# A change to a kernel

A Trainium2 kernel in raw Bass. Each change is traced through the code before it is run; then its result is given, and at the end why.

## The inputs

From the reference program:

~~~python
kernel_name = 'mk_early_fusion_embed_d1_tok_img768_r4_56ce98'
~~~

The reference program's inputs, by name, type and shape:

~~~text
x: float32 [8, 3, 96, 96]
x_txt: int32 [8, 128]
mask_BS_i1_0: int32 [8, 128]
L0_tok_conv_w: float32 [192, 3, 16, 16]
L0_tok_conv_b: float32 [192]
L0_tok_pos_table: float32 [1024, 192]
L0_txt_emb_word: float32 [8000, 192]
L0_txt_emb_pos: float32 [1024, 192]
L0_txt_emb_ln_s: float32 [192]
L0_txt_emb_ln_b: float32 [192]
L0_txt_Wq: float32 [4, 192, 192]
L0_txt_bq: float32 [4, 192]
L0_txt_Wk: float32 [4, 192, 192]
L0_txt_bk: float32 [4, 192]
L0_txt_Wv: float32 [4, 192, 192]
L0_txt_bv: float32 [4, 192]
L0_txt_Wo: float32 [4, 192, 192]
L0_txt_bo: float32 [4, 192]
L0_txt_ln1_s: float32 [4, 192]
L0_txt_ln1_b: float32 [4, 192]
L0_txt_W1: float32 [4, 192, 768]
L0_txt_b1: float32 [4, 768]
L0_txt_W2: float32 [4, 768, 192]
L0_txt_b2: float32 [4, 192]
L0_txt_ln2_s: float32 [4, 192]
L0_txt_ln2_b: float32 [4, 192]
L0_attn_w_q: float32 [192, 192]
L0_attn_w_k: float32 [192, 192]
L0_attn_w_v: float32 [192, 192]
L0_attn_w_o: float32 [192, 192]
L0_attn_b_o: float32 [192]
L0_ffn_in_weight: float32 [768, 192]
L0_ffn_in_bias: float32 [768]
L0_ffn_out_weight: float32 [768, 192]
~~~

## The kernel

This version passes the check below. Parts that the changes do not touch are left out, as marked.

~~~python
from contextlib import ExitStack
import numpy as np
import concourse.bass as bass
from concourse import mybir
F32 = mybir.dt.float32
F32R = mybir.dt.float32r
I32 = mybir.dt.int32
U32 = mybir.dt.uint32
ALU = mybir.AluOpType
ACT = mybir.ActivationFunctionType
AX_X = mybir.AxisListType.X
B, T, D, H, HD, L, FF = 8, 128, 192, 12, 16, 4, 768
# ... lines 13 to 15 left out
NH = N // 2
KT, KD = 2, 96
HG, R, PADH = 3, 4, 32
QKP = HG * R * PADH
FC = FF // 128
# ... lines 21 to 23 left out
PAIRS = B // 2
STEPS = L * PAIRS
W = 64
VA = HD + 1
SCALE = 0.25
MASKED = -1e30
# ... lines 30 to 36 stand in the diff
def program(nc, a_, out):
    ctx = ExitStack()
    with ctx:
# ... lines 40 to 47 left out
        ident = sb("ident", [128, 128])
# ... lines 49 to 52 left out
        wqkv = sb("wqkv", [KD + 1, KT, 2 * QKP + D])
        wo = sb("wo", [KD + 1, KT, D])
        w1 = sb("w1", [KD + 1, KT, FF])
# ... lines 56 to 60 left out
        jwo = sb("jwo", [KD + 1, KT, D])
        jw1 = sb("jw1", [KD + 1, KT, FF])
        jw2 = sb("jw2", [128, FC, D])
# ... lines 64 to 86 left out
        pair_in = sb("pair_in", [128, 2, D])
        hT = sb("hT", [KD + 1, KT, 2 * T])
# ... lines 89 to 124 left out
        qpad, kpad = (joint[:, (3 + 2 * i) * 2 * D:(5 + 2 * i) * 2 * D].rearrange("p (u h c d) -> p u h c d", u=2, h=H, c=2) for i in range(2))
        jva = sb("jva", [NH, 2, H, VA])
        jq_hi, jqT = (q_[:].rearrange("p g t -> p (g t)")[0:JR * PADH, 0:JG * 2 * NH].rearrange("p (g t) -> p g t", g=JG) for q_ in (q_hi, qT))
        jk_hi, jk_lo = (k_[:].rearrange("p g u r t -> p (g u r t)")[0:JR * PADH, 0:JG * JR * 2 * NH]
# ... lines 129 to 134 left out
        jatt = sb("jatt", [NH, 2, D])
        jaT = aT[:, :, 0:2 * NH]
        jz1 = sb("jz1", [NH, 2, D])
        jn1 = sb("jn1", [NH, 2, D])
        jx1T = h1T[:, :, 0:2 * NH]
        jf = f[:, :, 0:2 * NH]
# ... lines 141 to 146 stand in the diff
        s_words = sems("s_words_loaded", PAIRS)
        dma_w = {n: sem(f"s_dma_{n}") for n in ("wqkv", "wo", "ln1", "w1", "w2", "ln2")}
        ok_w = {n: sem(f"s_ok_{n}") for n in ("wqkv", "wo", "ln1", "w1", "w2", "ln2")}
# ... lines 150 to 158 left out
        s_pair_in, s_hT_ps, s_hT = sem("s_pair_in"), sem("s_hT_psum"), sem("s_hT")
        s_qk_ps, s_kh, s_qk = sem("s_qk_psum"), sem("s_qk_high"), sem("s_qk_split")
        def qk(s, hg):
            return HG * s + hg + 1
# ... lines 163 to 169 left out
        s_z = sems("s_z", 2)
# ... lines 171 to 173 left out
        s_up, s_gelu, s_down = sems("s_up_psum", 3), sems("s_gelu", 3), sem("s_down_psum")
# ... lines 175 to 182 left out
        s_stored = sem("s_result_stored")
        j_qdup, j_kdup, j_va = sem("j_q_doubled"), sem("j_k_doubled"), sem("j_values")
        j_qT_ps, j_kT_ps, j_qh, j_qT, j_kh, j_kl = (sem(f"j_{n}") for n in (
# ... lines 186 to 188 left out
        def half_of(b, c):
            return 2 * b + c + 1
        def nth(b, i):
            return JS * b + i + 1
        j_rden, j_att, j_aT_ps, j_aT, j_wo_ps = (sem(f"j_{n}") for n in ("rden", "att", "aT_ps", "aT", "wo_ps"))
        j_z1, j_st, j_mv, j_ve, j_rs, j_n1 = (sem(f"j_{n}") for n in ("z1", "stats", "mean_var", "var_eps", "rstd", "n1"))
        j_x1T_ps, j_x1T, j_down = (sem(f"j_{n}") for n in ("x1T_ps", "x1T", "down"))
        j_out = sem("j_out")
        j_up, j_gelu = sems("j_up", 2), sems("j_gelu", 2)
        block = ctx.enter_context(nc.Block())
        @block.sync
        def _(sp):
# ... lines 201 to 212 left out
            def load(name, l):
# ... lines 214 to 219 left out
                else:
                    dst = {"wqkv": wqkv, "wo": wo, "w1": w1}[name]
# ... lines 222 to 256 left out
            def load_heads(b):
                for j in range(3):
                    src = qkv_dram[j][bass.ds(b, 1), :].rearrange("o (h p c) -> p (o h) c", h=H, c=2 * HD)
                    sp.dma_start(raw[j].rearrange("p h u d -> p h (u d)"), src).then_inc(s_heads[j], 16)
# ... lines 261 to 266 left out
            sp.wait_ge(s_z[1], STEPS + 1)
            for i in range(3):
                sp.wait_ge(s_qkv_stored[i], 16)
            load_heads(0)
            store_qkv(2)
# ... lines 272 to 286 stand in the diff
            g = nc.gpsimd
            pool.wait_ge(s_rows, 1)
# ... lines 289 to 311 left out
            def stage(s):
                pool.wait_ge(s_hid, s + 1)
                if not isinstance(s, int) or s > 0:
                    pool.wait_ge(s_hT_ps, s)
                g.tensor_copy(pair_in[:], hid[:, bass.ds(s, 1), :, :].rearrange("p o u d -> p (o u) d")).then_inc(s_pair_in, 1)
            def rstd(which, done):
                pool.wait_ge(s_mv[which], done)
                g.tensor_tensor(ve[which][:], mv[which][:, :, 1], eps[:, 0, :], ALU.add).then_inc(s_ve[which], 1)
                pool.wait_ge(s_ve[which], done)
                g.tensor_tensor(rs[which][:], ve[which][:], neg_half[:, 0:2], ALU.pow).then_inc(s_rs[which], 1)
            def centre_steps(s, lo, hi):
                for i in range(lo, hi):
                    u, hg = i // HG, i % HG
                    pool.wait_ge(s_max, group(s, i))
                    m = mx[:, u, R * hg:R * hg + R].unsqueeze(2).to_broadcast([128, R, T])
                    g.tensor_tensor(ps[i][:], ps[i][:], m, ALU.subtract).then_inc(s_centred, 1)
            def with_bias(y):
                pool.wait_ge(s_h1, y + 1)
# ... lines 330 to 349 stand in the diff
                step(s, False, False)
            step(STEPS - 1, False, True)
            def x_rstd(p):
                for u in range(2):
                    pool.wait_ge(s_xmv[u], p + 1)
                    g.tensor_tensor(xve[u][:], xmv[u][:, :, 1], eps[0:NH, 1, :], ALU.add).then_inc(s_xve[u], 1)
# ... lines 356 to 397 left out
        def _(act):
            a = nc.scalar
            def qk_high(s, hg, first):
# ... lines 401 to 407 stand in the diff
                    i = a.activation(k_hi[rows_, hg, :, r, :], ps_[rows_, 2 * T:4 * T].rearrange("p (u t) -> p u t", u=2), ACT.Copy)
                i.then_inc(s_kh, 1)
            def values(s, first):
                act.wait_ge(s_v_ps, s + 1)
                if not first:
                    act.wait_ge(s_pv, group(s - 1, TS - 1))
                a.activation(va[:, :, :, 0:HD], M_BANK[0][:, 0:2 * D].rearrange("p (u h d) -> p u h d", u=2, h=H), ACT.Copy).then_inc(s_va, 1)
            def transposed_attention(y, first):
                act.wait_ge(s_aT_ps, y + 1)
# ... lines 417 to 428 stand in the diff
            def prob_T(s, i, first):
                act.wait_ge(s_pT_ps, group(s, i))
                if i >= 2:
                    act.wait_ge(s_pv, group(s, i - 2))
                elif not first:
# ... lines 434 to 465 stand in the diff
                step(s, False)
            step(STEPS - 1, False, last=True)
            transposed_attention(STEPS - 1, False)
            def qkv_out(p, first):
                for i in range(6):
                    act.wait_ge(s_qkv_ps, sixth(p, i))
                    if not first:
# ... lines 473 to 498 stand in the diff
                a.activation(jps[i % 4], jps[i % 4], ACT.Exp, scale=SCALE).then_inc(j_prob_s, 1)
            def j_prob_T(b, i, first):
                act.wait_ge(j_pT_ps, nth(b, i))
# ... lines 502 to 540 stand in the diff
            v.memset(ones_row[:], 1.0).then_inc(s_z[1], 1)
            v.memset(tick[:], 0.0).then_inc(j_out, 1)
            v.memset(va[:, :, :, HD:VA], 1.0)
            for t_ in (hT, aT, h1T):
# ... lines 545 to 547 left out
            v.tensor_scalar(ids_low[:], ids[:], 0, VOCAB, ALU.is_lt, ALU.mult).then_inc(s_ids_step, 1)
            dve.wait_ge(s_ids_step, 1)
            v.tensor_tensor(ids_up[:], ids[:], ids_low[:], ALU.add).then_inc(s_ids_step, 1)
# ... lines 551 to 555 left out
            for p in range(PAIRS):
# ... lines 557 to 575 left out
                v.tensor_tensor(hid[:, p, :, :], words[:, two, :], emb_ln[:, 1:2, :].to_broadcast([T, 2, D]), ALU.add).then_inc(s_hid, 1)
# ... lines 577 to 580 left out
            for c in range(2):
                dve.wait_ge(s_img_ps[c], 1)
                v.tensor_tensor(img[:, 2 * c:2 * c + 2, :], bank[c][0:IP, 0:2 * D].rearrange("p (c d) -> p c d", c=2),
                                img_pos[:].unsqueeze(1).to_broadcast([IP, 2, D]), ALU.add).then_inc(s_img[c], 1)
            def hT_copy(s, first):
# ... lines 586 to 594 stand in the diff
                    rows_ = slice(PADH * r, PADH * r + PADH)
                    i = v.tensor_tensor(k_lo[rows_, hg, :, r, :], ps_[rows_, 2 * T:4 * T].rearrange("p (u t) -> p u t", u=2),
                                        k_hi[rows_, hg, :, r, :].bitcast(F32), ALU.subtract)
                i.then_inc(s_qk, 1)
            def mask_and_max(s, i, first):
                u, hg = i // HG, i % HG
                dve.wait_ge(s_score, group(s, i))
                if not first:
                    dve.wait_ge(s_pT_ps, group(s - 1, i))
                m = mask[:, bass.ds(s, 1), u, :].to_broadcast([128, R, T])
# ... lines 605 to 613 stand in the diff
                v.tensor_tensor(den[:], o[:, :, :, HD], pad_sum[:], ALU.add).then_inc(s_norm[1], 1)
# ... lines 615 to 619 left out
                v.tensor_tensor(att[:].rearrange("p u (h d) -> p (u h) d", h=H),
                                O_BANK[:, 0:2 * H * VA].rearrange("p (u h d) -> p (u h) d", u=2, h=H)[:, :, 0:HD],
                                rden[:].rearrange("p u h -> p (u h)").unsqueeze(2).to_broadcast([128, 2 * H, HD]), ALU.mult).then_inc(s_att, 1)
# ... lines 623 to 654 left out
            def h1T_copy(y, first):
                dve.wait_ge(s_h1T_ps, y + 1)
                if not first:
                    dve.wait_ge(s_up[2], y)
                v.tensor_copy(h1T[0:KD, :, :], M_BANK[0][0:KD, :].rearrange("p (k t) -> p k t", k=KT)).then_inc(s_h1T, 1)
            def second_sum(y):
                dve.wait_ge(s_down, y + 1)
                dve.wait_ge(s_h1b, y + 1)
                residual_stats(1, y, M_BANK[2], h1b[:])
            def second_norm(y):
# ... lines 665 to 696 stand in the diff
                i.then_inc(s_xst[u], 1)
# ... lines 698 to 743 left out
            second_norm(STEPS - 1)
            with dve.Fori(1, PAIRS) as n:
                x_pair(n)
            def j_q_split(b):
# ... lines 748 to 759 stand in the diff
                dve.wait_ge(j_score, nth(b, i))
                s_ = S_BANK[i % 2][0:NH, 0:JR * 2 * NH].rearrange("p (r t) -> p r t", r=JR)
                v.tensor_reduce(jmx[:, i, :], s_, AX_X, ALU.max).then_inc(j_max, 1)
                dve.wait_ge(j_max, JS * b + i + 1)
                if i >= 4:
                    dve.wait_ge(j_pT_ps, nth(b, i - 4))
                elif not first:
                    dve.wait_ge(j_pT_ps, nth(b - 1, i + JS - 4))
                v.tensor_tensor(jps[i % 4], s_, jmx[:, i, :].unsqueeze(2).to_broadcast([NH, JR, 2 * NH]), ALU.subtract).then_inc(j_centred, 1)
            def j_normalise(b, first):
                dve.wait_ge(j_pv, JS * (b + 1))
# ... lines 771 to 773 left out
                if not first:
                    dve.wait_ge(j_aT_ps, b)
                v.tensor_tensor(jatt[:].rearrange("p u (h d) -> p (u h) d", h=H),
                                O_BANK[0:NH, 0:2 * H * VA].rearrange("p (u h d) -> p (u h) d", u=2, h=H)[:, :, 0:HD],
# ... lines 778 to 784 stand in the diff
                    i = v.bn_stats(xst[0][:, h, :], jz1[:, h, :])
# ... lines 786 to 791 left out
            def j_norm(y, first):
                dve.wait_ge(j_mv, y + 1)
                dve.wait_ge(j_rs, y + 1)
                if not first:
                    dve.wait_ge(j_x1T_ps, y)
                for h in range(2):
                    i = v.tensor_scalar(jn1[:, h, :], jz1[:, h, :], xmv[0][:, h, 0:1], xrs[0][:, h:h + 1], ALU.subtract, ALU.mult)
                i.then_inc(j_n1, 1)
            def j_x1T_copy(y, first):
# ... lines 801 to 823 stand in the diff
                    j_k_split(b + 1, 1)
# ... lines 825 to 830 stand in the diff
            j_centre(0, 0, True)
            j_step(0, True)
            j_step(1, False, second=True)
            with dve.Fori(2, B - 1) as b:
# ... lines 835 to 841 left out
        def _(pe):
# ... lines 843 to 854 left out
            def transposed(src, dst, n, done):
                for k in range(KT):
                    for u in range(2):
                        i = t.transpose(dst[0:KD, (2 * k + u) * n:(2 * k + u + 1) * n], src[:, u, k * KD:(k + 1) * KD], ident[0:n, 0:n])
# ... lines 859 to 885 stand in the diff
                                     wqkv[0:kdim(k), k, 2 * QKP:2 * QKP + D], start=(k == 0), stop=(k == 1))
                i.then_inc(s_v_ps, 1)
            def score(s, i, first):
                u, hg = i // HG, i % HG
                if u == 0:
                    pe.wait_ge(s_qk, qk(s, hg))
                if i >= 2:
                    pe.wait_ge(s_masked, group(s, i - 2))
                elif not first:
                    pe.wait_ge(s_masked, group(s - 1, i + TS - 2))
                for part, keys in enumerate((k_hi, k_lo)):
                    m = t.matmul(S_BANK[i % 2][:, :], qT[:, hg, u * T:(u + 1) * T], keys[:, hg, u, :, :].rearrange("p r t -> p (r t)"),
                                 start=(part == 0), stop=(part == 1))
                m.then_inc(s_score, 1)
            def transpose_probs(s, i):
                pe.wait_ge(s_prob, group(s, i))
                for r in range(R):
                    m = t.transpose(T_BANK[i % 2][:, r * T:(r + 1) * T], ps[i][:, r, :], ident[:])
                m.then_inc(s_pT_ps, 1)
            def weigh(s, i, first):
                u, hg = i // HG, i % HG
                if i == 0:
                    pe.wait_ge(s_va, s + 1)
                    if not first:
                        pe.wait_ge(s_att, s)
                pe.wait_ge(s_pT, group(s, i))
                for r in range(R):
                    h = R * hg + r
                    m = t.matmul(O_BANK[:, (u * H + h) * VA:(u * H + h + 1) * VA], pT[i % 2][:, r, :], va[:, u, h, :], start=True, stop=True)
                m.then_inc(s_pv, 1)
# ... lines 916 to 928 stand in the diff
                                     start=(k == 0), stop=(k == 1))
# ... lines 930 to 935 left out
            def mlp_up(y, c):
                if c == 0:
                    pe.wait_ge(s_h1T, y + 1)
                    pe.wait_ge(ok_w["w1"], y + 1)
# ... lines 940 to 946 stand in the diff
                for c in range(3):
                    pe.wait_ge(s_gelu[c], y + 1)
# ... lines 949 to 952 left out
                i.then_inc(s_down, 1)
            def step(s, first, last=False):
                y = None if first else s - 1
                project_v(s)
                score(s, 2, first)
# ... lines 958 to 994 stand in the diff
                project_qk(0, hg)
            score(0, 0, True)
            score(0, 1, True)
# ... lines 998 to 1001 left out
            def j_transpose(n, u, first):
                pe.wait_ge(s_xn[u], n + 1)
                if first:
                    pe.wait_ge(s_masked, group(STEPS - 1, TS - 2 + u))
# ... lines 1006 to 1034 left out
                    j_project(n, u, False)
            pe.wait_ge(s_qkv_sb, 6 * PAIRS)
# ... lines 1037 to 1086 stand in the diff
                g, half = i // 2, i % 2
                if i == 0:
                    pe.wait_ge(j_qT, half_of(b, 1))
                    pe.wait_ge(j_kl, half_of(b, 1))
                if i >= 2:
                    pe.wait_ge(j_centred, nth(b, i - 2))
                elif not first:
                    pe.wait_ge(j_centred, nth(b - 1, i + JS - 2))
# ... lines 1095 to 1098 left out
            def j_transpose_probs(b, i):
                pe.wait_ge(j_prob_s, nth(b, i))
                for r in range(JR):
                    for k in range(2):
                        m = t.transpose(T_BANK[i % 2][0:NH, (2 * r + k) * NH:(2 * r + k + 1) * NH], jps[i % 4][:, r, k * NH:(k + 1) * NH], ident[0:NH, 0:NH])
                m.then_inc(j_pT_ps, 1)
            def j_weigh(b, i, first):
                g, half = i // 2, i % 2
                if i == 0:
                    pe.wait_ge(j_va, b + 1)
# ... lines 1109 to 1111 left out
                for r in range(JR):
                    for k in range(2):
                        c = (half * H + JR * g + r) * VA
                        m = t.matmul(O_BANK[0:NH, c:c + VA], jpT[i % 2][:, r, k, :], jva[:, k, JR * g + r, :], start=(k == 0), stop=(k == 1))
                m.then_inc(j_pv, 1)
            def j_step(b, first, last=False):
                y = None if first else b - 1
# ... lines 1119 to 1144 stand in the diff
                j_step(b, False)
            j_step(B - 1, False, last=True)
# ... lines 1147 to 1153 stand in the diff
    from concourse.bass_utils import run_bass_kernel_spmd
    g = {k: np.asarray(v) for k, v in inputs.items()}
# ... lines 1156 to 1167 left out
    at = np.searchsorted(np.arange(1 / 32, 1, 1 / 32, dtype=np.float32), np.arange(0, 1 - 1e-6, 1 / side, dtype=np.float32), side="right")
# ... lines 1169 to 1181 left out
        "wqkv": np.stack([np.concatenate([tiles(heads(txt("Wq")[l]), heads(txt("bq")[l])), tiles(heads(txt("Wk")[l]), heads(txt("bk")[l])),
                                          tiles(txt("Wv")[l], txt("bv")[l])], 2) for l in range(L)]),
        "wo": np.stack([tiles(txt("Wo")[l], txt("bo")[l]) for l in range(L)]),
        "w1": np.stack([tiles(txt("W1")[l], txt("b1")[l]) for l in range(L)]),
# ... lines 1186 to 1190 left out
        "jwo": tiles(g["L0_attn_w_o"].T, g["L0_attn_b_o"]),
        "jw1": tiles(g["L0_ffn_in_weight"].T, g["L0_ffn_in_bias"]),
# ... lines 1193 to 1201 left out
~~~

## The check

Each version is built for the chip and then run in the instruction-level simulator with its race detector on. The run must end, and the outputs must be finite and agree with the reference within bounds. A version can fail by a data race, a semaphore race, a deadlock, NaN or inf, wrong values, a read of memory that it has not written, or a refusal by the build. The simulator fills memory that was never written with NaN and refuses most reads of bytes that still belong to an earlier tile.

## Change 1, to the kernel above

~~~diff
--- before.py
+++ after.py
@@ -30,7 +30,6 @@
 PADKEYS = W
 EPS_TXT, EPS_JOINT = 1e-12, 1e-5
 VOCAB = 8000
-J_GELU_AT = 3
 TS = 6
 JG, JR = 4, 3
 JS = 2 * JG
@@ -141,6 +140,8 @@
         jout = sb("jout", [NH, 2, D])
         bank = [ctx.enter_context(nc.psum_tensor(f"bank{i}", [128, 512], F32)) for i in range(8)]
         S_BANK, T_BANK, O_BANK, M_BANK = bank[0:2], bank[2:4], bank[4], bank[5:8]
+        UP_AT, QK_AT = (1, 0, 2), (1, 0, 1)
+        JUP_AT, JQ_AT, JK_AT = (1, 0), (2, 1), (0, 2)
         s_ids, s_embtab, s_mask, s_patches, s_conv, s_const = (sem(f"s_{n}_loaded") for n in (
             "ids", "embtab", "mask", "patches", "conv", "const"))
         s_jw = sem("s_joint_weights_loaded")
@@ -272,15 +273,19 @@
             store_qkv(3)
             for i in range(6):
                 sp.wait_ge(s_qkv_stored[i], 16 * PAIRS)
-            with sp.Fori(1, B) as b:
-                sp.wait_ge(j_qdup, b)
-                sp.wait_ge(j_kdup, b)
-                sp.wait_ge(j_va, b)
-                load_heads(b)
+            def next_heads(b):
+                sp.wait_ge(j_qdup, b + 1)
+                sp.wait_ge(j_kdup, b + 1)
+                sp.wait_ge(j_va, b + 1)
+                load_heads(b + 1)
+            next_heads(0)
+            with sp.Fori(1, B - 1) as b:
+                next_heads(b)
                 sp.wait_ge(j_out, b + 1)
                 sp.dma_start(out[bass.ds(b - 1, 1)].rearrange("o (p u) d -> p (o u) d", u=2), jout[:]).then_inc(s_stored, 16)
-            sp.wait_ge(j_out, B + 1)
-            sp.dma_start(out[B - 1].rearrange("(p u) d -> p u d", u=2), jout[:]).then_inc(s_stored, 16)
+            for b in range(B - 2, B):
+                sp.wait_ge(j_out, b + 2)
+                sp.dma_start(out[b].rearrange("(p u) d -> p u d", u=2), jout[:]).then_inc(s_stored, 16)
             sp.wait_ge(s_stored, 16 * B)
         @block.gpsimd
         def _(pool):
@@ -330,20 +335,23 @@
                 pool.wait_ge(ok_w["w2"], y + 1)
                 g.tensor_tensor(h1b[:], h1[:], b2[:].unsqueeze(1).to_broadcast([128, 2, D]), ALU.add).then_inc(s_h1b, 1)
             def step(s, first, last):
-                centre_steps(s, 2, 3)
+                centre_steps(s, 2, 4)
                 if not first:
                     rstd(0, s)
-                centre_steps(s, 3, 4)
+                centre_steps(s, 4, 5)
                 if not first:
                     with_bias(s - 1)
-                centre_steps(s, 4, TS)
-                if not last:
-                    stage(s + 1)
+                centre_steps(s, 5, TS)
+                if not last:
+                    centre_steps(s + 1, 0, 2)
                 if not first:
                     rstd(1, s)
-                if not last:
-                    centre_steps(s + 1, 0, 2)
+                if not last and not isinstance(s, int):
+                    stage(s + 2)
+                elif not last and s + 2 < STEPS:
+                    stage(s + 2)
             stage(0)
+            stage(1)
             centre_steps(0, 0, 2)
             step(0, True, False)
             with pool.Fori(1, STEPS - 1) as s:
@@ -401,7 +409,7 @@
                 act.wait_ge(s_qk_ps, qk(s, hg))
                 if not first:
                     act.wait_ge(s_score, group(s - 1, HG + hg))
-                ps_ = M_BANK[hg % 3]
+                ps_ = M_BANK[QK_AT[hg]]
                 a.activation(q_hi[:, hg, :], ps_[:, 0:2 * T], ACT.Copy)
                 for r in range(R):
                     rows_ = slice(PADH * r, PADH * r + PADH)
@@ -417,12 +425,11 @@
                 if not first:
                     act.wait_ge(s_wo_ps, y)
                 a.activation(aT[0:KD, :, :], M_BANK[1][0:KD, :].rearrange("p (k t) -> p k t", k=KT), ACT.Copy).then_inc(s_aT, 1)
-            def gelus(y, first):
-                for c in range(3):
-                    act.wait_ge(s_up[c], y + 1)
-                    if c == 0 and not first:
-                        act.wait_ge(s_down, y)
-                    a.activation(f[:, 2 * c:2 * c + 2, :], M_BANK[(1 + c) % 3][:, :].rearrange("p (c t) -> p c t", c=2), ACT.Gelu).then_inc(s_gelu[c], 1)
+            def gelu(y, c, first=False):
+                act.wait_ge(s_up[c], y + 1)
+                if c == 0 and not first:
+                    act.wait_ge(s_down, y)
+                a.activation(f[:, 2 * c:2 * c + 2, :], M_BANK[UP_AT[c]][:, :].rearrange("p (c t) -> p c t", c=2), ACT.Gelu).then_inc(s_gelu[c], 1)
             def prob(s, i):
                 act.wait_ge(s_centred, group(s, i))
                 a.activation(ps[i][:], ps[i][:], ACT.Exp, scale=SCALE).then_inc(s_prob, 1)
@@ -434,32 +441,39 @@
                     act.wait_ge(s_pv, group(s - 1, i + TS - 2))
                 a.activation(pT[i % 2][:], T_BANK[i % 2][:, :].rearrange("p (r t) -> p r t", r=R), ACT.Copy).then_inc(s_pT, 1)
             def step(s, first, second=False, last=False):
-                prob(s, 0)
                 values(s, first)
-                prob(s, 1)
                 if not first:
                     transposed_attention(s - 1, second)
                 prob_T(s, 0, first)
+                prob_T(s, 1, first)
                 prob(s, 2)
-                prob_T(s, 1, first)
+                prob_T(s, 2, first)
                 prob(s, 3)
-                prob_T(s, 2, first)
+                prob_T(s, 3, first)
                 prob(s, 4)
-                prob_T(s, 3, first)
                 prob(s, 5)
                 if not first:
-                    gelus(s - 1, second)
+                    gelu(s - 1, 0, second)
                 prob_T(s, 4, first)
                 if not last:
                     qk_high(s + 1, 0, False)
+                if not first:
+                    gelu(s - 1, 1)
                 prob_T(s, 5, first)
                 if not last:
                     qk_high(s + 1, 1, False)
+                if not first:
+                    gelu(s - 1, 2)
+                if not last:
                     qk_high(s + 1, 2, False)
+                    prob(s + 1, 0)
+                    prob(s + 1, 1)
             act.wait_ge(s_vset, 1)
             act.wait_ge(s_pset, 1)
             for hg in range(HG):
                 qk_high(0, hg, True)
+            prob(0, 0)
+            prob(0, 1)
             step(0, True)
             step(1, False, second=True)
             with act.Fori(2, STEPS - 1) as s:
@@ -473,26 +487,27 @@
                         act.wait_ge(s_qkv_stored[i], 16 * p)
                     a.activation(qkv[i][:], bank[2 + i % 3][0:NH, 0:2 * D].rearrange("p (h d) -> p h d", h=2), ACT.Copy).then_inc(s_qkv_sb, 1)
             qkv_out(0, True)
-            gelus(STEPS - 1, False)
+            for c in range(3):
+                gelu(STEPS - 1, c)
             with act.Fori(1, PAIRS) as p:
                 qkv_out(p, False)
             def j_transposed_attention(y, first):
                 act.wait_ge(j_aT_ps, y + 1)
                 if not first:
                     act.wait_ge(j_wo_ps, y)
-                a.activation(jaT[0:KD, :, :], M_BANK[1][0:KD, 0:4 * NH].rearrange("p (k t) -> p k t", k=KT), ACT.Copy).then_inc(j_aT, 1)
+                a.activation(jaT[0:KD, :, :], M_BANK[2][0:KD, 0:4 * NH].rearrange("p (k t) -> p k t", k=KT), ACT.Copy).then_inc(j_aT, 1)
             def j_q_high(b, first):
                 for c in range(2):
                     act.wait_ge(j_qT_ps, half_of(b, c))
                     if c == 0 and not first:
                         act.wait_ge(j_score, nth(b - 1, JS - 1))
-                    a.activation(jq_hi[:, 2 * c:2 * c + 2, :], M_BANK[1 + c][0:JR * PADH, 0:4 * NH].rearrange("p (g t) -> p g t", g=2),
+                    a.activation(jq_hi[:, 2 * c:2 * c + 2, :], M_BANK[JQ_AT[c]][0:JR * PADH, 0:4 * NH].rearrange("p (g t) -> p g t", g=2),
                                  ACT.Copy).then_inc(j_qh, 1)
             def j_k_high(b, c):
                 act.wait_ge(j_kT_ps, half_of(b, c))
                 for r in range(JR):
                     rows_ = slice(PADH * r, PADH * r + PADH)
-                    i = a.activation(jk_hi[rows_, 2 * c:2 * c + 2, r, :], M_BANK[c][rows_, 0:4 * NH].rearrange("p (g t) -> p g t", g=2), ACT.Copy)
+                    i = a.activation(jk_hi[rows_, 2 * c:2 * c + 2, r, :], M_BANK[JK_AT[c]][rows_, 0:4 * NH].rearrange("p (g t) -> p g t", g=2), ACT.Copy)
                 i.then_inc(j_kh, 1)
             def j_prob(b, i):
                 act.wait_ge(j_centred, nth(b, i))
@@ -502,39 +517,53 @@
                 if i >= 2 or not first:
                     act.wait_ge(j_pv, JS * b + i - 1)
                 a.activation(jpT[i % 2], T_BANK[i % 2][0:NH, 0:JR * 2 * NH].rearrange("p (r k t) -> p r k t", r=JR, k=2), ACT.Copy).then_inc(j_pT, 1)
-            def j_gelus(y, first):
-                for c in range(2):
-                    act.wait_ge(j_up[c], y + 1)
-                    if c == 0 and not first:
-                        act.wait_ge(j_down, y)
-                    a.activation(jf[:, 3 * c:3 * c + 3, :], M_BANK[1 + c][:, 0:6 * NH].rearrange("p (c t) -> p c t", c=3), ACT.Gelu).then_inc(j_gelu[c], 1)
+            def j_gelu_of(y, c, first=False):
+                act.wait_ge(j_up[c], y + 1)
+                if c == 0 and not first:
+                    act.wait_ge(j_down, y)
+                a.activation(jf[:, 3 * c:3 * c + 3, :], M_BANK[JUP_AT[c]][:, 0:6 * NH].rearrange("p (c t) -> p c t", c=3), ACT.Gelu).then_inc(j_gelu[c], 1)
             def j_step(b, first, second=False, last=False):
-                j_prob(b, 0)
                 if not first:
                     j_transposed_attention(b - 1, second)
-                for i in range(JS):
-                    if i == J_GELU_AT and not first:
-                        j_gelus(b - 1, second)
-                    if i + 1 < JS:
-                        j_prob(b, i + 1)
-                    j_prob_T(b, i, first)
-                    if not last and i == JS - 3:
-                        j_q_high(b + 1, False)
-                    if not last and i == JS - 2:
-                        j_k_high(b + 1, 0)
+                j_prob_T(b, 0, first)
+                j_prob(b, 1)
+                j_prob(b, 2)
+                j_prob_T(b, 1, first)
+                j_prob(b, 3)
+                j_prob_T(b, 2, first)
+                j_prob(b, 4)
+                j_prob_T(b, 3, first)
+                j_prob(b, 5)
+                if not first:
+                    j_gelu_of(b - 1, 0, second)
+                j_prob_T(b, 4, first)
+                if not first:
+                    j_gelu_of(b - 1, 1)
+                j_prob(b, 6)
+                j_prob_T(b, 5, first)
+                if not last:
+                    j_q_high(b + 1, False)
+                j_prob_T(b, 6, first)
+                j_prob(b, 7)
+                if not last:
+                    j_k_high(b + 1, 0)
+                j_prob_T(b, 7, first)
                 if not last:
                     j_k_high(b + 1, 1)
+                    j_prob(b + 1, 0)
             act.wait_ge(s_pset, 3)
             j_q_high(0, True)
             j_k_high(0, 0)
             j_k_high(0, 1)
+            j_prob(0, 0)
             j_step(0, True)
             j_step(1, False, second=True)
             with act.Fori(2, B - 1) as b:
                 j_step(b, False)
             j_step(B - 1, False, last=True)
             j_transposed_attention(B - 1, False)
-            j_gelus(B - 1, False)
+            j_gelu_of(B - 1, 0)
+            j_gelu_of(B - 1, 1)
         @block.vector
         def _(dve):
             v = nc.vector
@@ -586,9 +615,9 @@
                 dve.wait_ge(s_hT_ps, s + 1)
                 if not first:
                     dve.wait_ge(s_v_ps, s)
-                v.tensor_copy(hT[0:KD, :, :], M_BANK[1][0:KD, :].rearrange("p (k t) -> p k t", k=KT)).then_inc(s_hT, 1)
+                v.tensor_copy(hT[0:KD, :, :], M_BANK[2][0:KD, :].rearrange("p (k t) -> p k t", k=KT)).then_inc(s_hT, 1)
             def qk_split(s, hg):
-                ps_ = M_BANK[hg % 3]
+                ps_ = M_BANK[QK_AT[hg]]
                 dve.wait_ge(s_kh, qk(s, hg))
                 v.scalar_tensor_tensor(qT[:, hg, :], q_hi[:, hg, :].bitcast(F32), low_rows[:, 0:1], ps_[:, 0:2 * T], ALU.mult, ALU.add)
                 for r in range(R):
@@ -605,9 +634,10 @@
                 v.tensor_tensor(ps[i][:], S_BANK[i % 2][:, :].rearrange("p (r t) -> p r t", r=R), m, ALU.add).then_inc(s_masked, 1)
                 dve.wait_ge(s_masked, group(s, i))
                 v.tensor_reduce(mx[:, u, R * hg:R * hg + R], ps[i][:], AX_X, ALU.max).then_inc(s_max, 1)
-            def normalise(s, first):
+            def padded_keys(s):
                 dve.wait_ge(s_max, group(s, TS - 1))
                 v.tensor_scalar(pad_sum[:], mx[:], 0.5 * MASKED, float(PADKEYS), ALU.is_lt, ALU.mult).then_inc(s_norm[0], 1)
+            def normalise(s, first):
                 dve.wait_ge(s_norm[0], s + 1)
                 dve.wait_ge(s_pv, group(s, TS - 1))
                 o = O_BANK[:, 0:2 * H * VA].rearrange("p (u h d) -> p u h d", u=2, h=H)
@@ -665,32 +695,30 @@
                 norm_apply(1, y, ln2, hid[:, bass.ds(y + PAIRS, 1), :, :].rearrange("p o u d -> p (o u) d"), s_hid)
             def step(s, first, second=False, last=False):
                 mask_and_max(s, 2, first)
+                mask_and_max(s, 3, first)
                 if not first:
                     first_sum(s - 1)
-                mask_and_max(s, 3, first)
+                mask_and_max(s, 4, first)
                 if not first:
                     first_norm(s - 1, second)
-                mask_and_max(s, 4, first)
-                if not first:
                     h1T_copy(s - 1, second)
                 mask_and_max(s, 5, first)
+                padded_keys(s)
                 if not last:
                     hT_copy(s + 1, False)
-                if not first:
-                    second_sum(s - 1)
-                if not last:
                     qk_split(s + 1, 0)
-                if not first:
-                    second_norm(s - 1)
-                if last:
+                    qk_split(s + 1, 1)
+                    mask_and_max(s + 1, 0, False)
+                else:
                     for u in range(2):
                         x_stats(u, u, 0)
                 normalise(s, first)
                 if not last:
-                    qk_split(s + 1, 1)
-                    mask_and_max(s + 1, 0, False)
                     qk_split(s + 1, 2)
                     mask_and_max(s + 1, 1, False)
+                if not first:
+                    second_sum(s - 1)
+                    second_norm(s - 1)
             def x_stats(u, b, n):
                 for h in range(2):
                     i = v.bn_stats(xst[u][:, h, :], x[:, bass.ds(b, 1), h, :].rearrange("p o d -> p (o d)"))
@@ -748,12 +776,12 @@
                 for c in range(2):
                     dve.wait_ge(j_qh, half_of(b, c))
                     v.scalar_tensor_tensor(jqT[:, 2 * c:2 * c + 2, :], jq_hi[:, 2 * c:2 * c + 2, :].bitcast(F32), low_rows[0:JR * PADH, 0:1],
-                                           M_BANK[1 + c][0:JR * PADH, 0:4 * NH].rearrange("p (g t) -> p g t", g=2), ALU.mult, ALU.add).then_inc(j_qT, 1)
+                                           M_BANK[JQ_AT[c]][0:JR * PADH, 0:4 * NH].rearrange("p (g t) -> p g t", g=2), ALU.mult, ALU.add).then_inc(j_qT, 1)
             def j_k_split(b, c):
                 dve.wait_ge(j_kh, half_of(b, c))
                 for r in range(JR):
                     rows_ = slice(PADH * r, PADH * r + PADH)
-                    i = v.tensor_tensor(jk_lo[rows_, 2 * c:2 * c + 2, r, :], M_BANK[c][rows_, 0:4 * NH].rearrange("p (g t) -> p g t", g=2),
+                    i = v.tensor_tensor(jk_lo[rows_, 2 * c:2 * c + 2, r, :], M_BANK[JK_AT[c]][rows_, 0:4 * NH].rearrange("p (g t) -> p g t", g=2),
                                         jk_hi[rows_, 2 * c:2 * c + 2, r, :].bitcast(F32), ALU.subtract)
                 i.then_inc(j_kl, 1)
             def j_centre(b, i, first):
@@ -778,7 +806,7 @@
                                 jrden[:].rearrange("p u h -> p (u h)").unsqueeze(2).to_broadcast([NH, 2 * H, HD]), ALU.mult).then_inc(j_att, 1)
             def j_first_sum(y):
                 dve.wait_ge(j_wo_ps, y + 1)
-                v.tensor_tensor(jz1[:], M_BANK[2][0:NH, 0:2 * D].rearrange("p (h d) -> p h d", h=2),
+                v.tensor_tensor(jz1[:], M_BANK[0][0:NH, 0:2 * D].rearrange("p (h d) -> p h d", h=2),
                                 x[:, bass.ds(y, 1), :, :].rearrange("p o h d -> p (o h) d"), ALU.add).then_inc(j_z1, 1)
                 dve.wait_ge(j_z1, y + 1)
                 for h in range(2):
@@ -801,23 +829,26 @@
                 dve.wait_ge(j_x1T_ps, y + 1)
                 if not first:
                     dve.wait_ge(j_up[1], y)
-                v.tensor_copy(jx1T[0:KD, :, :], M_BANK[0][0:KD, 0:4 * NH].rearrange("p (k t) -> p k t", k=KT)).then_inc(j_x1T, 1)
+                v.tensor_copy(jx1T[0:KD, :, :], M_BANK[2][0:KD, 0:4 * NH].rearrange("p (k t) -> p k t", k=KT)).then_inc(j_x1T, 1)
             def j_second_sum(y, first):
                 dve.wait_ge(j_down, y + 1)
                 if not first:
                     dve.wait_ge(s_stored, 16 * y)
-                v.tensor_tensor(jout[:], M_BANK[0][0:NH, 0:2 * D].rearrange("p (h d) -> p h d", h=2), jz1[:], ALU.add).then_inc(j_out, 1)
+                v.tensor_tensor(jout[:], M_BANK[1][0:NH, 0:2 * D].rearrange("p (h d) -> p h d", h=2), jz1[:], ALU.add).then_inc(j_out, 1)
             def j_step(b, first, second=False, last=False):
-                for i in range(1, JS):
-                    j_centre(b, i, first)
-                    if i == 1 and not first:
-                        j_first_sum(b - 1)
-                    if i == 2 and not first:
-                        j_norm(b - 1, second)
-                    if i == 3 and not first:
-                        j_x1T_copy(b - 1, second)
-                    if i == 6 and not first:
-                        j_second_sum(b - 1, second)
+                j_centre(b, 1, first)
+                j_centre(b, 2, first)
+                if not first:
+                    j_first_sum(b - 1)
+                j_centre(b, 3, first)
+                if not first:
+                    j_norm(b - 1, second)
+                j_centre(b, 4, first)
+                if not first:
+                    j_x1T_copy(b - 1, second)
+                j_centre(b, 5, first)
+                j_centre(b, 6, first)
+                j_centre(b, 7, first)
                 if not last:
                     j_q_split(b + 1)
                     j_k_split(b + 1, 0)
@@ -825,6 +856,8 @@
                 j_normalise(b, first)
                 if not last:
                     j_centre(b + 1, 0, False)
+                if not first:
+                    j_second_sum(b - 1, second)
             j_q_split(0)
             j_k_split(0, 0)
             j_k_split(0, 1)
@@ -859,27 +892,25 @@
                 i.then_inc(done, 1)
             def kdim(k):
                 return KD + k
-            def project_in(s, y=None):
+            def project_in(s):
                 pe.wait_ge(s_pair_in, s + 1)
-                if y is not None:
-                    pe.wait_ge(s_gelu[0], y + 1)
-                transposed(pair_in, M_BANK[1], T, s_hT_ps)
+                transposed(pair_in, M_BANK[2], T, s_hT_ps)
             def project_qk(s, hg, y=None):
                 if hg == 0:
                     pe.wait_ge(s_hT, s + 1)
                     pe.wait_ge(ok_w["wqkv"], s + 1)
-                    if y is not None:
-                        pe.wait_ge(s_gelu[2], y + 1)
-                if hg == 2 and y is not None:
-                    pe.wait_ge(s_z[1], y + 2)
+                if hg == 2:
+                    pe.wait_ge(s_qk, qk(s, 0))
+                elif y is not None:
+                    pe.wait_ge(s_gelu[hg], y + 1)
                 for j in range(2):
                     c = j * QKP + hg * 128
                     for k in range(KT):
-                        i = t.matmul(M_BANK[hg % 3][:, j * 2 * T:(j + 1) * 2 * T], wqkv[0:kdim(k), k, c:c + 128],
+                        i = t.matmul(M_BANK[QK_AT[hg]][:, j * 2 * T:(j + 1) * 2 * T], wqkv[0:kdim(k), k, c:c + 128],
                                      hT[0:kdim(k), k, :], start=(k == 0), stop=(k == 1))
                 i.then_inc(s_qk_ps, 1)
             def project_v(s):
-                pe.wait_ge(s_qk, qk(s, 0))
+                pe.wait_ge(s_qk, qk(s, 1))
                 for u in range(2):
                     for k in range(KT):
                         i = t.matmul(M_BANK[0][:, u * D:(u + 1) * D], hT[0:kdim(k), k, u * T:(u + 1) * T],
@@ -916,13 +947,12 @@
             def transpose_attention(y, last=False):
                 pe.wait_ge(s_att, y + 1)
                 if not last:
-                    pe.wait_ge(s_qk, qk(y + 1, 1))
+                    pe.wait_ge(s_qk, qk(y + 1, 2))
                 transposed(att, M_BANK[1], T, s_aT_ps)
             def project_out(y, last=False):
                 pe.wait_ge(s_aT, y + 1)
                 pe.wait_ge(ok_w["wo"], y + 1)
-                if not last:
-                    pe.wait_ge(s_qk, qk(y + 1, 2))
+                pe.wait_ge(s_z[1], y + 1)
                 for u in range(2):
                     for k in range(KT):
                         i = t.matmul(M_BANK[2][:, u * D:(u + 1) * D], aT[0:kdim(k), k, u * T:(u + 1) * T], wo[0:kdim(k), k, :],
@@ -940,7 +970,7 @@
                 for q in range(2):
                     m = 2 * c + q
                     for k in range(KT):
-                        i = t.matmul(M_BANK[(1 + c) % 3][:, q * 2 * T:(q + 1) * 2 * T], w1[0:kdim(k), k, m * 128:(m + 1) * 128],
+                        i = t.matmul(M_BANK[UP_AT[c]][:, q * 2 * T:(q + 1) * 2 * T], w1[0:kdim(k), k, m * 128:(m + 1) * 128],
                                      h1T[0:kdim(k), k, :], start=(k == 0), stop=(k == 1))
                 i.then_inc(s_up[c], 1)
             def mlp_down(y):
@@ -958,37 +988,42 @@
                 if not first:
                     transpose_attention(y)
                 transpose_probs(s, 0)
+                score(s, 3, first)
                 if not first:
                     project_out(y)
-                score(s, 3, first)
                 weigh(s, 0, first)
                 transpose_probs(s, 1)
                 score(s, 4, first)
                 weigh(s, 1, first)
                 transpose_probs(s, 2)
+                score(s, 5, first)
                 weigh(s, 2, first)
                 if not first:
                     mlp_in(y)
                 transpose_probs(s, 3)
-                score(s, 5, first)
-                if not first:
-                    for c in range(3):
-                        mlp_up(y, c)
+                if not first:
+                    mlp_up(y, 0)
+                if not last:
+                    project_in(s + 1)
                 weigh(s, 3, first)
                 transpose_probs(s, 4)
-                if not last:
-                    project_in(s + 1, y)
+                if not first:
+                    mlp_up(y, 1)
+                if not last:
+                    project_qk(s + 1, 0, y)
                 weigh(s, 4, first)
+                transpose_probs(s, 5)
+                if not first:
+                    mlp_up(y, 2)
+                if not last:
+                    project_qk(s + 1, 1, y)
+                    score(s + 1, 0, False)
+                weigh(s, 5, first)
+                if not last:
+                    project_qk(s + 1, 2)
                 if not first:
                     mlp_down(y)
-                transpose_probs(s, 5)
-                if not last:
-                    project_qk(s + 1, 0, y)
-                weigh(s, 5, first)
-                if not last:
-                    project_qk(s + 1, 1)
-                    score(s + 1, 0, False)
-                    project_qk(s + 1, 2, y)
+                if not last:
                     score(s + 1, 1, False)
             project_in(0)
             for hg in range(HG):
@@ -1037,50 +1072,60 @@
             pe.wait_ge(s_z[1], STEPS + 1)
             pe.wait_ge(s_xT[0], PAIRS)
             pe.wait_ge(s_xT[1], PAIRS)
-            def j_heads(b, y=None):
-                for pad, made, done, at in ((qpad, j_qdup, j_qT_ps, (1, 2)), (kpad, j_kdup, j_kT_ps, (0, 1))):
-                    pe.wait_ge(made, b + 1)
-                    for c in range(2):
-                        if at[c] == 0 and y is not None:
-                            pe.wait_ge(j_out, y + 2)
-                        if pad is kpad and c == 1:
-                            pe.wait_ge(j_qT, half_of(b, 0))
-                        for g in range(2):
-                            for h in range(2):
-                                h0 = JR * (2 * c + g)
-                                i = t.transpose(M_BANK[at[c]][0:JR * PADH, (2 * g + h) * NH:(2 * g + h + 1) * NH],
-                                                pad[:, h, h0:h0 + JR].rearrange("p r c d -> p (r c d)"), ident[0:NH, 0:NH])
-                        i.then_inc(done, 1)
+            def j_queries(b, y=None):
+                pe.wait_ge(j_qdup, b + 1)
+                for c in range(2):
+                    if c == 1 and y is not None:
+                        pe.wait_ge(j_gelu[0], y + 1)
+                    split_heads(qpad, c, M_BANK[JQ_AT[c]], j_qT_ps)
+            def j_keys(b, y=None):
+                pe.wait_ge(j_kdup, b + 1)
+                for c in range(2):
+                    if c == 1:
+                        pe.wait_ge(j_qT, half_of(b, 0))
+                    elif y is not None:
+                        pe.wait_ge(j_gelu[1], y + 1)
+                    split_heads(kpad, c, M_BANK[JK_AT[c]], j_kT_ps)
+            def split_heads(pad, c, dst, done):
+                for g in range(2):
+                    for h in range(2):
+                        h0 = JR * (2 * c + g)
+                        i = t.transpose(dst[0:JR * PADH, (2 * g + h) * NH:(2 * g + h + 1) * NH],
+                                        pad[:, h, h0:h0 + JR].rearrange("p r c d -> p (r c d)"), ident[0:NH, 0:NH])
+                i.then_inc(done, 1)
             def j_transpose_attention(y, last=False):
                 pe.wait_ge(j_att, y + 1)
                 if not last:
                     pe.wait_ge(j_kl, half_of(y + 1, 1))
-                transposed(jatt, M_BANK[1], NH, j_aT_ps)
+                transposed(jatt, M_BANK[2], NH, j_aT_ps)
             def j_project_out(y):
                 pe.wait_ge(j_aT, y + 1)
                 for h in range(2):
                     for k in range(KT):
-                        i = t.matmul(M_BANK[2][0:NH, h * D:(h + 1) * D], jaT[0:kdim(k), k, h * NH:(h + 1) * NH], jwo[0:kdim(k), k, :],
+                        i = t.matmul(M_BANK[0][0:NH, h * D:(h + 1) * D], jaT[0:kdim(k), k, h * NH:(h + 1) * NH], jwo[0:kdim(k), k, :],
                                      start=(k == 0), stop=(k == 1))
                 i.then_inc(j_wo_ps, 1)
             def j_mlp_in(y):
                 pe.wait_ge(j_n1, y + 1)
-                transposed(jn1, M_BANK[0], NH, j_x1T_ps)
-            def j_mlp_up(y):
-                pe.wait_ge(j_x1T, y + 1)
-                for c in range(2):
-                    for q in range(3):
-                        m = 3 * c + q
-                        for k in range(KT):
-                            i = t.matmul(M_BANK[1 + c][:, q * 2 * NH:(q + 1) * 2 * NH], jw1[0:kdim(k), k, m * 128:(m + 1) * 128],
-                                         jx1T[0:kdim(k), k, :], start=(k == 0), stop=(k == 1))
-                    i.then_inc(j_up[c], 1)
-            def j_mlp_down(y):
+                transposed(jn1, M_BANK[2], NH, j_x1T_ps)
+            def j_mlp_up(y, c):
+                if c == 0:
+                    pe.wait_ge(j_x1T, y + 1)
+                    pe.wait_ge(j_out, y + 1)
+                for q in range(3):
+                    m = 3 * c + q
+                    for k in range(KT):
+                        i = t.matmul(M_BANK[JUP_AT[c]][:, q * 2 * NH:(q + 1) * 2 * NH], jw1[0:kdim(k), k, m * 128:(m + 1) * 128],
+                                     jx1T[0:kdim(k), k, :], start=(k == 0), stop=(k == 1))
+                i.then_inc(j_up[c], 1)
+            def j_mlp_down(y, b=None):
                 pe.wait_ge(j_gelu[0], y + 1)
                 pe.wait_ge(j_gelu[1], y + 1)
+                if b is not None:
+                    pe.wait_ge(j_qT, half_of(b, 1))
                 for h in range(2):
                     for c in range(FC):
-                        i = t.matmul(M_BANK[0][0:NH, h * D:(h + 1) * D], jf[:, c, h * NH:(h + 1) * NH], jw2[:, c, :],
+                        i = t.matmul(M_BANK[1][0:NH, h * D:(h + 1) * D], jf[:, c, h * NH:(h + 1) * NH], jw2[:, c, :],
                                      start=(c == 0), stop=(c == FC - 1))
                 i.then_inc(j_down, 1)
             def j_scores(b, i, first):
@@ -1119,26 +1164,48 @@
                 j_scores(b, 1, first)
                 if not first:
                     j_transpose_attention(y)
-                for i in range(JS):
-                    j_transpose_probs(b, i)
-                    if i == 0 and not first:
-                        j_project_out(y)
-                    if i == 3 and not first:
-                        j_mlp_up(y)
-                    if i == 5 and not first:
-                        j_mlp_down(y)
-                    if i + 2 < JS:
-                        j_scores(b, i + 2, first)
-                    if i == JS - 3 and not last:
-                        j_heads(b + 1, y)
-                    if i >= 1:
-                        j_weigh(b, i - 1, first)
-                    if i == 2 and not first:
-                        j_mlp_in(y)
-                j_weigh(b, JS - 1, first)
+                j_transpose_probs(b, 0)
+                j_scores(b, 2, first)
+                if not first:
+                    j_project_out(y)
+                j_weigh(b, 0, first)
+                j_transpose_probs(b, 1)
+                j_scores(b, 3, first)
+                j_weigh(b, 1, first)
+                j_transpose_probs(b, 2)
+                j_scores(b, 4, first)
+                j_weigh(b, 2, first)
+                if not first:
+                    j_mlp_in(y)
+                j_transpose_probs(b, 3)
+                j_scores(b, 5, first)
+                if not first:
+                    j_mlp_up(y, 0)
+                j_weigh(b, 3, first)
+                j_transpose_probs(b, 4)
+                j_scores(b, 6, first)
+                if not first:
+                    j_mlp_up(y, 1)
+                j_weigh(b, 4, first)
+                j_transpose_probs(b, 5)
+                j_scores(b, 7, first)
+                if not last:
+                    j_queries(b + 1, y)
+                j_weigh(b, 5, first)
+                j_transpose_probs(b, 6)
+                if not last:
+                    j_keys(b + 1, y)
+                j_weigh(b, 6, first)
+                j_transpose_probs(b, 7)
+                if not first and not last:
+                    j_mlp_down(y, b + 1)
+                elif not first:
+                    j_mlp_down(y)
+                j_weigh(b, 7, first)
                 if not last:
                     j_scores(b + 1, 0, False)
-            j_heads(0)
+            j_queries(0)
+            j_keys(0)
             j_scores(0, 0, True)
             j_step(0, True)
             with pe.Fori(1, B - 1) as b:
@@ -1147,7 +1214,8 @@
             j_transpose_attention(B - 1, last=True)
             j_project_out(B - 1)
             j_mlp_in(B - 1)
-            j_mlp_up(B - 1)
+            for c in range(2):
+                j_mlp_up(B - 1, c)
             j_mlp_down(B - 1)
 def kernel(**inputs):
     import concourse.bacc as bacc
~~~

### Trace

1. Hunks in order.
- Constants: `J_GELU_AT` goes.
- `UP_AT`, `QK_AT`, `JUP_AT`, `JQ_AT`, `JK_AT` rename banks inside M0..M2.
- SP: `next_heads`, and the last two stores are peeled.
- Pool: `centre_steps` regrouped, `stage` runs two steps ahead.
- ACT text: per-chunk `gelu`; `prob(s+1,0..1)` moves to the step's end.
- ACT joint: aT read from M2, q/k/up banks remapped, unrolled order.
- DVE text: hT from M2, `padded_keys` split out, step reordered. DVE joint: wo from M0, x1T from M2, down from M1, second sum last.
- PE text and joint: banks, waits and order follow.

2. Text bank M1, PE step s, y=s-1. `transpose_attention(y)` waits `s_qk, qk(y + 1, 2)`, covering q/k group 2. `mlp_up(y,0)` follows `project_out`, which waited `s_aT`. `project_qk(s+1,0)` waits `s_gelu[0]`. Group 2 waits `s_qk, qk(s, 0)`, and DVE's group 0 split itself waited for ACT's `s_kh`. Both readers are covered.

3. Bank M0. `project_v(s)` waits `qk(s, 1)`. ACT reads V, and `weigh(s,0)` waits `s_va` before `mlp_in`. `mlp_up(y,1)` comes after chunk 0 waited `s_h1T`, the reader of M0. `project_qk(s+1,1)` waits `s_gelu[1]`. In step 0 y is None, and `s_va` has already covered the V read.

4. Bank M2. `project_out(y)` waits `s_z[1] >= y+1`. The memset gives 1 and `second_sum(y-1)` gives y+1, so the old down result has been read. `project_in(s+1)` writes M2 after `s_h1T`, and on DVE `first_sum` precedes that copy. `mlp_up(y,2)` follows the `s_hT` wait. `mlp_down` waits all three gelus. The tail, y=15, needs `s_z[1]` at 16, which `second_sum(14)` supplies at the end of DVE's last step.

5. Can `stage` run off the end? The Pool loop has s=1..14, so `stage(s + 2)` reaches 16 while STEPS=16. It reads `hid[:,16]`. `second_norm(y)` writes `hid[y+PAIRS]`, so index 16 comes from y=12, and `s_hid >= 17` is 4+13. It was reached in DVE step 13, so the bytes exist. Its other wait, `s_hT_ps >= 16`, is `project_in(15)` in PE step 14. It overwrites `pair_in` only after the last reader: a wasted copy.

6. `stage(1)` up front waits `s_hid >= 2` and `s_hT_ps >= 1`. `project_in(0)` needs only `stage(0)`, issued earlier. For a middle trip s=5, `stage(7)` needs `s_hid >= 8`, thus y=3, done in DVE step 4. `project_in(6)` used the copy staged in Pool step 4.

7. Text deadlock, first half of step s. PE does score 2, transpose, probs 0, score 3, out. DVE does max 2, max 3, `first_sum`, and ACT does values then aT. Probs 0 were exponentiated in the previous ACT step. Score 4 follows weigh 1 and needs masked(s,2), already available. `mlp_in` needs `first_norm`, which needs max 4 and Pool's `rstd(0,s)`. That stands after centre 3, so it is free. Probs 3 need prob 3, before prob_T 3 on ACT. Pool's `with_bias` precedes centre 5 and needs only `s_h1`.

8. Second half. `project_qk(s+1,0)` needs hT (DVE after max 5, whose score is issued) and gelu 0 (ACT after prob 5, before prob_T 4). Group 1 needs gelu 1, before prob_T 5. `score(s+1,0)` needs split 0. `mlp_down` needs gelu 2, between `qk_high` 1 and 2. `qk_high` 2 needs `project_qk(s+1,2)`, issued before `mlp_down`. `score(s+1,1)` needs split 1 and masked(s,5). DVE's split 2 then max(s+1,1) then `second_sum` are all supplied. Pool centres s+1 groups 0 and 1 before `rstd(1,s)`, which DVE needs only in `second_norm`, after both maxima. No cycle.

9. Do early maxima damage `mx` or `pad_sum`? `padded_keys(s)` reads all of `mx` before `mask_and_max(s+1,0)` on the same engine. Pool's read of group 0 ended before `s_pT_ps` group(s,0), which the mask waits for. `pad_sum(s)` is written after `normalise(s-1)`, and its reader, `normalise(s)`, waits `s_norm[0] >= s+1`. Each counter still climbs in group order 2..5, 0, 1.

10. WAR on the q/k buffers: `qk_high(s+1,hg)` waits `s_score` group(s,3+hg). h1b is rewritten after `s_h1`, which DVE raises after the earlier `second_sum`. T_BANK reuse: probs i follow weigh i-2, which waited `s_pT`. That closes those buffers.

11. In the last DVE step `x_stats(u,u,0)` now precedes `second_norm(14)`. The lines filling `x` are left out. If pair 0 depends on text output, that is hid index 16, ready since y=12. The printed lines show no need for y=14.

12. Joint banks, step b. aT in M2 waits `j_kl` half (b,1). Wo in M0 follows that wait too. x1T in M2 follows `j_aT`. Up 0 in M1 waits `j_out >= y+1`, the second sum of y-1. Up 1 in M0 follows `j_x1T`, after `j_first_sum`. Query 0 goes to M2 after x1T was copied, query 1 to M1 after `j_gelu[0]`. Key 0 goes to M0 after `j_gelu[1]`, key 1 to M2 after `j_qT` half 0. Down in M1 waits `j_qT` half (b+1,1). At b=7 no query is there and gelu 0 suffices. Initial use follows `s_z[1] >= STEPS+1`.

13. Joint cycles. `j_keys` c=1 blocks PE before weigh 6. It needs DVE centre 7 (score 7 issued, probs 3 done) and ACT `j_q_high` after prob_T 5 (probs 5 issued). Probs 6 need prob 6, before prob_T 5. Probs 7 need prob 7, after prob_T 6, and `tp` 6 is issued. Weigh 7 needs prob_T 7, behind `j_k_high(b+1,0)`, whose keys are issued. `j_scores(b+1,0)` needs both key splits, before `j_normalise`. ACT's `prob(b+1,0)` comes after everything that score needs.

14. SP. `next_heads(0)` loads batch 1; b=1..6 loads 2..7 before waiting `j_out >= b+1`. That order matters, since `j_second_sum(b-1)` now sits after `j_centre(b+1,0)`. Loop stores cover 0..5, the tail waits 8 and 9 for 6 and 7. `s_stored >= 16*y` in step b needs store b-2, made in trip b-1. Each load waits for the consumers of the previous raw data. The duplicating engine's lines are left out.

15. New operands are the same shapes in other M banks, within 128 by 512 fp32. ACT, DVE and PE may touch PSUM as used; `jz1` is read by the second sum before the next first sum on DVE.

16. No fault was found. The riskiest new access is `project_out` writing M2 over the previous down result, closed by `pe.wait_ge(s_z[1], y + 1)`. The extra `stage(16)` is closed by `s_hid >= 17`. What remains uncertain are unseen weight-load, Pool-joint and `x` lines. The forecast is a pass.

Verdict before the run: it passes the check (chance of passing: 82 in 100).

### Result

The version failed with a data race.

~~~text
RaceCondition: Single-core race (core 0)
WRITE(jz1) without proper synchronization with prior op READ(jz1) which is DVE instruction #1239, but this WRITE is only synchronized with DVE instructions through #1238.
Prior Instruction I-2184 : DVE TensorTensor wait:S[s_result_stored]>=96 out=[dt.float32@jout_set:[[384, 82], [1, 384]]] in=[dt.float32@bank6_set:[[512, 82], [1, 384]], dt.float32@jz1_set:[[384, 82], [1, 384]]] op=AluOpType.add  update:S[j_out]++1
Current Instruction I-2186 : DVE TensorTensor wait:S[j_wo_ps]>=8 out=[dt.float32@jz1_set:[[384, 82], [1, 384]]] in=[dt.float32@bank5_set:[[512, 82], [1, 384]], dt.float32@hid_set+2688:[[7680, 82], [1, 384]]] op=AluOpType.add  update:S[j_z1]++1
~~~

## Trying a fix

The current instruction writes `jz1` after waiting `j_wo_ps` for 8, so it is `j_first_sum(7)`. The prior one reads `jz1` and waits `s_result_stored` for 96 = 16*6, so it is `j_second_sum(6)`. The change moved `j_second_sum(b - 1, second)` to the end of DVE's `j_step`, and the tail's `j_first_sum(B - 1)` likely follows it directly. Issue order alone does not prove that read finished; `j_wo_ps` comes from PE and counts attention output. In other steps `j_centre(b, 1, first)` and `j_centre(b, 2, first)` wait on later DVE increments of `j_max` first. The repair must supply completion of the previous sum. The opening memset raises `j_out` to 1 and sum y-1 raises it to y+1, so `j_first_sum` itself can wait for that and cover every caller.

~~~diff
--- before.py
+++ after.py
@@ -806,4 +806,5 @@
                                 jrden[:].rearrange("p u h -> p (u h)").unsqueeze(2).to_broadcast([NH, 2 * H, HD]), ALU.mult).then_inc(j_att, 1)
             def j_first_sum(y):
+                dve.wait_ge(j_out, y + 1)
                 dve.wait_ge(j_wo_ps, y + 1)
                 v.tensor_tensor(jz1[:], M_BANK[0][0:NH, 0:2 * D].rearrange("p (h d) -> p h d", h=2),
~~~

For y=7 the wait asks for 8, raised by the very sum that reads `jz1`, so its completion is known before the write. For y=0 the memset has supplied 1. Every needed increment stands earlier in DVE's own order, so no cycle can form. The remaining risk is a second fault in the tail, hidden until now; its printed bank accesses and the wait for store 6 recount cleanly, so a pass is likely. Chance of passing: 90 in 100.

The patched version passed the check.

The run confirms that waiting for `j_out` orders the `jz1` write and that no second fault stood behind it; the patched version was not run on a chip. The patch cures the fault. In the looped steps the wait is already met, so the new order binds in the tail, and no part of the change is given up. A wait just before the tail's call would also do; that its call follows directly was a guess at left-out lines.

## Why change 1 failed

The message supplies the deciding rule: issue order on DVE does not synchronize a write with an earlier read there; a wait that covers the read's completion does. In the passing kernel the second sum stood at `i == 6`, before `j_centre(b, 7)` with its `j_max` wait, and before the normalise whose `j_att` leads to `j_wo_ps`.

Harm on a chip is not settled: the Trainium skill's VectorE page measures stale same-engine reads after writes, which is not this write after read.

The trace in hindsight. Step 15 went wrong. It closed `jz1` with "read by the second sum before the next first sum on DVE", which is issue order taken for completion. It tested no wait, least of all for the final `j_first_sum`.

Tracing `j_wo_ps` back through `j_aT` and `j_aT_ps` to `j_att`, with `j_normalise(b, first)` now printed above `j_second_sum(b - 1, second)`, would have shown the gap.

Step 9 also argued "on the same engine" for `mx`. One wait that orders that case is the `dve.wait_ge(s_masked, group(s, i))` between the addition and the reduce that writes `mx`. Step 4 gave the `s_hT` wait as cover for `mlp_up(y,2)`. In the last step no `project_in` exists, and the cover is instead `s_h1T`, raised after the first sum has read M2. Step 7 said that score 4 follows weigh 1, but PE's text `step` issues `score(s, 4, first)` before `weigh(s, 1, first)`. It also said that `with_bias` needs only `s_h1`, though it waits for `ok_w["w2"]` as well. None of these slips bears on this fault.

To carry over. When a read is moved to the end of a loop body, trace the next overwrite of that buffer in the peeled tail as well, and name the completion wait that covers the read even if both instructions are on DVE.
